# A change to a kernel

A Trainium2 kernel in raw Bass. Each change is traced through the code before it is run; then its result is given, and at the end why.

## The inputs

From the reference program:

~~~python
kernel_name = 'mk_conv_seq_d4_conv_nchw128_r2_268997'
~~~

The reference program's inputs, by name, type and shape:

~~~text
x: float32 [8, 64, 32, 32]
L0_conv_qkv_w: float32 [192, 64]
L0_conv_proj_w: float32 [64, 64]
L0_conv_attn_gn_g: float32 [64]
L0_conv_attn_gn_b: float32 [64]
L0_conv_he_dw_w: float32 [192, 1, 3, 3]
L0_conv_he_gn1_g: float32 [192]
L0_conv_he_gn1_b: float32 [192]
L0_conv_he_pw_w: float32 [192, 192]
L0_conv_he_gn2_g: float32 [192]
L0_conv_he_gn2_b: float32 [192]
L0_conv_alpha: float32 [1]
L0_conv_ffn_w1: float32 [128, 64]
L0_conv_ffn_gn1_g: float32 [128]
L0_conv_ffn_gn1_b: float32 [128]
L0_conv_ffn_w2: float32 [64, 128]
L0_conv_ffn_gn2_g: float32 [64]
L0_conv_ffn_gn2_b: float32 [64]
L1_conv_conv1_w: float32 [64, 64, 3, 3]
L1_conv_add1_w: float32 [64, 64, 3, 3]
L1_conv_bn1_g: float32 [64]
L1_conv_bn1_b: float32 [64]
L1_conv_conv2_w: float32 [64, 64, 3, 3]
L1_conv_add2_w: float32 [64, 64, 3, 3]
L1_conv_bn2_g: float32 [64]
L1_conv_bn2_b: float32 [64]
L2_conv_w1: float32 [64, 64, 3, 3]
L2_conv_w2: float32 [64, 64, 3, 3]
L2_conv_gamma1: float32 [64]
L2_conv_beta1: float32 [64]
L2_conv_mean1: float32 [64]
L2_conv_var1: float32 [64]
L2_conv_gamma2: float32 [64]
L2_conv_beta2: float32 [64]
L2_conv_mean2: float32 [64]
L2_conv_var2: float32 [64]
L3_conv_rb_w1: float32 [64, 64, 3, 3]
L3_conv_rb_b1: float32 [64]
L3_conv_rb_bn1: float32 [4, 64]
L3_conv_rb_w2: float32 [64, 64, 3, 3]
L3_conv_rb_b2: float32 [64]
L3_conv_rb_bn2: float32 [4, 64]
L3_conv_off_w: float32 [54, 64, 3, 3]
L3_conv_off_b: float32 [54]
L3_conv_dc_w: float32 [64, 64, 3, 3]
L3_conv_dc_b: float32 [64]
L3_conv_bn1: float32 [4, 64]
L3_conv_cv2_w: float32 [64, 64, 1, 1]
L3_conv_bn2: float32 [4, 64]
~~~

## The kernel

This version passes the check below. Parts that the changes do not touch are left out, as marked.

~~~python
from contextlib import ExitStack
import numpy as np
import concourse.bass as bass
from concourse import mybir
F32 = mybir.dt.float32
BF16 = mybir.dt.bfloat16
I32 = mybir.dt.int32
ALU = mybir.AluOpType
ACT = mybir.ActivationFunctionType
AX = mybir.AxisListType
ds = bass.ds
B, CH, H, W = 8, 64, 32, 32
HALVES = 2
NB = B // HALVES
PX = H * W
HP, WP = H + 2, W + 2
TAPS = 9
BANK = 512
NBANK = NB * PX // BANK
HW2 = H // 2
NTOK = HW2 * HW2
HEADS, HD = 8, 8
TOPK = NTOK // 2
ROUNDS = 3
AIM = TOPK - 4 * ROUNDS
STEP = 0.0085
TAKEN = -1.0e30
MAGIC = 12582912.0
LEVELS = 15.0
DG = 2
CG = CH // DG
TP = H + 2
NENT = TP * TP
# ... lines 34 to 38 left out
NJ, NI = 4, 16
# ... lines 40 to 66 left out
def constants():
# ... lines 68 to 72 left out
    c["ident"] = np.eye(128)
    c["mean8"] = (p[:, None] // 8 == p[None] // 8) / 8.0
    c["mean4"] = (p[:, None] // 4 == p[None] // 4) / 4.0
    c["sum8"] = (p[:, None] // 8 == p[None] // 8) * 1.0
    c["mean_pair"] = (pch[:, None] == pch[None]) / 2.0
# ... lines 78 to 83 stand in the diff
    c["adder_out"] = np.concatenate(one, 1)
    sign = np.ones((3, 3, NJ, NI))
    for q, chain in enumerate(CHAIN):
        for j in range(NJ):
            for tx in chain[1:]:
# ... lines 89 to 97 left out
    gx = x[:, :, None, None, None] + (k % 3 - 1)
    q = np.arange(HALVES)[None, :, None] * DG + np.arange(DG)
    full = (128, TILES, HALVES, DG, TAPS)
    c["grid_y"] = np.broadcast_to(gy, full).reshape(128, -1)
# ... lines 102 to 108 stand in the diff
    return ap.rearrange("(c one) -> c one", one=1)
class Stats:
    def __init__(self, sem, sb, name, m, ps):
        self.m, self.ps, self.n = m, ps, 0
# ... lines 113 to 115 left out
        self.mean, self.dev, self.var = (sb(name + x, [128, m]) for x in ("_mean", "_dev", "_var"))
        self.scale, self.bias = sb(name + "_scale", [128, m]), sb(name + "_bias", [128, m])
        self.eps = None
    def dve(self, v, m, gamma, beta, eps, n=0):
        mean, dev, var, scale, bias = (t[:, 0:m] for t in (self.mean, self.dev, self.var, self.scale, self.bias))
# ... lines 121 to 150 left out
def program(nc, A, C, out):
    tables = [nc.dram_tensor(f"neighbours{b}", [HALVES * DG * NENT, 4 * CG], F32).ap() for b in range(NB)]
    outer = ExitStack()
    with outer:
        def osb(n, s, d=F32):
            return outer.enter_context(nc.sbuf_tensor(n, s, d))
        K = {n: osb("c_" + n, [128, C[n].shape[1]]) for n in SMALL}
        X = osb("X", [128, NB * PX])
        XP = osb("XP", [128, NB, HP, WP])
        PS = outer.enter_context(nc.psum_tensor("PS", [128, NBANK, BANK], F32))
        P2 = osb("P2", [128, NB, HP, WP])
        RAW2 = osb("RAW2", [64, 2, 128, TAPS])
        BNV = osb("BNV", [128, 4])
        BV2 = osb("BV2", [128, 4, 2])
        BV3 = osb("BV3", [128, 4, 4])
        BIAS3 = osb("BIAS3", [128, 5])
        W1 = osb("W1", [128, TAPS, 128])
        W2 = osb("W2", [128, TAPS, 128], BF16)
        RAW1 = P2[0:64, :, :, :].rearrange("p b y x -> p (b y x)")[:, 0:4 * 128 * TAPS]\
# ... lines 170 to 181 left out
        def phase(fn, recycle=False):
            with ExitStack() as st:
                def sb(n, s, d=F32):
                    return st.enter_context(nc.sbuf_tensor(f"{fn.__name__}_{n}", s, d))
                def sem(n):
                    if recycle:
                        recycled.append(nc.alloc_semaphore(name=f"{fn.__name__}_{n}"))
                        return recycled[-1]
                    return st.enter_context(nc.semaphore(f"{fn.__name__}_{n}"))
                recycled = []
                fn(st, sb, sem)
                if recycle:
                    nc.clear_and_free_semaphores(recycled)
                    nc.all_engine_barrier()
# ... lines 196 to 198 left out
        HI = lay0.enter_context(nc.sbuf_tensor("HI", [128, 3, NB, HW2 + 2, HW2 + 2], F32))
# ... lines 200 to 206 left out
        DW = lay0.enter_context(nc.sbuf_tensor("DW", [128, 3, NB, HW2, HW2], F32))
        HE = lay0.enter_context(nc.sbuf_tensor("HE", [128, 3, TAPS], F32))
# ... lines 209 to 217 left out
        def asb(n, shape, d=F32):
            return atn.enter_context(nc.sbuf_tensor(n, shape, d))
        GROUPS = NB * HEADS
        qk_all = asb("qk", [128, 2, (NB + 1) * NTOK])
        VT = asb("VT", [128, NB * HALVES, HEADS, 2, HD + 1])
        VTf = VT[:, :, :, :, :].rearrange("p a b c d -> p (a b c d)")
        SUMS = asb("SUMS", [128, GROUPS, 2, 2, HD + 1])
        START = asb("START", [128, 4 * GROUPS])
        SLOPE = asb("SLOPE", [128, 4 * GROUPS])
        NEXT = asb("NEXT", [128, 4 * GROUPS])
        COUNT = asb("COUNT", [128, 4 * GROUPS])
        REDO = asb("REDO", [128, 1], I32)
        def attention(st, sb, sem):
# ... lines 231 to 251 left out
            row_sq = sb("row_sq", [128, 4 * GROUPS])
            nload, nraw, nvec = [0], [0], [0]
            rawx = sb("rawx", [64, 17, 128])
            with nc.Block() as blk:
                @blk.sync
                def _(sp):
                    def load(dst, src, done=loads):
                        sp.dma_start(dst, src).then_inc(done, 16)
                        (nload if done is loads else nvec)[0] += 16
# ... lines 261 to 278 left out
                    sp.wait_ge(vecs, nvec[0])
                    sp.wait_ge(loads, nload[0])
                @blk.scalar
                def _(a):
                    def load(dst, src):
                        a.dma_start(dst, src).then_inc(raws, 16)
                        nraw[0] += 16
# ... lines 286 to 293 left out
                    a.wait_ge(qk_ns, 1)
                    a.activation(sq[:, :, :].rearrange("p a f -> p (a f)"),
                                 PS[:, 0:4, :].rearrange("p a f -> p (a f)"), ACT.Sqrt).then_inc(qk_nrm, 1)
                    a.wait_ge(kt_ps, 1)
# ... lines 298 to 309 stand in the diff
                @blk.tensor
                def _(t):
                    t.wait_ge(loads, nload[0])
                    t.wait_ge(raws, nraw[0])
# ... lines 314 to 367 left out
                def _(v):
# ... lines 369 to 427 left out
                        v.tensor_scalar(KM[:, b, :], K["head"][:, :], ksum[:, b:b + 1], None, ALU.mult)
# ... lines 429 to 442 left out
                    for b in range(NB):
                        v.tensor_copy(by_group(START, b), by_tile(0, b))
                        v.tensor_copy(by_group(row_sq, b), by_tile(1, b))
                    v.drain()
                    v.tensor_tensor(COUNT[:, :], START[:, :], START[:, :], ALU.mult)
                    v.drain()
# ... lines 449 to 455 stand in the diff
                        v.tensor_copy(V12t[:, i, :, :], v0(n, NB))
# ... lines 457 to 475 stand in the diff
            WK = sb("WK", [128, 4, NTOK])
            E = sb("E", [128, 4, NTOK])
# ... lines 478 to 563 stand in the diff
                        for par in range(2):
                            b, hh = (g >> 3), (g & 7)
                            a.activation(stage[:, par, :, :], qk_all[:, 0, ds(b * NTOK, NTOK)]
                                         .rearrange("p (t n) -> p t n", t=2), ACT.Copy,
                                         scale=K["head"][:, ds(hh * 2 + par, 1)])
                        a.drain().then_inc(staged, 1)
                    def take_scores(g):
# ... lines 571 to 582 stand in the diff
                        a.drain()
                    def finish(g, left):
                        a.wait_ge(p_done, g + 1)
                        a.activation(flat(EW), flat(WK), ACT.Exp)
                        a.drain().then_inc(e_done, 1)
                        a.wait_ge(pt_ps, g + 1)
                        a.activation(flat(PT), PS[:, 2:4, :].rearrange("p a f -> p (a f)"), ACT.Copy).then_inc(pt_sb, 1)
                        if left >= 1:
                            exponentials(g + 1)
                        if left >= 2:
                            a.wait_ge(s_used, g + 2)
# ... lines 594 to 596 left out
                        a.wait_ge(o_ps, g + 1)
# ... lines 598 to 611 left out
                def _(t):
                    t.sem_inc(e_done, 1)
                    def scores(g):
                        t.wait_ge(staged, g + 1)
                        for par in range(2):
                            for nt in range(2):
                                mm = t.matmul(PS[:, par, NTOK * nt:NTOK * nt + NTOK], stage[:, par, nt, :],
                                              qk_all[:, 1, ds((g >> 3) * NTOK, NTOK)], start=True, stop=True)
                        mm.then_inc(s_ps, 1)
                    def turn(g):
                        t.wait_ge(e_done, g + 2)
                        for u in range(4):
                            for mt in range(2):
                                c = 256 * (u % 2) + 128 * mt
                                tok = slice(128 * mt, 128 * mt + 128)
                                t.matmul(PS[:, 2 + u // 2, c:c + 128], E[:, u, tok], K["ident"][:, :],
                                         start=True, stop=False)
                                mm = t.matmul(PS[:, 2 + u // 2, c:c + 128], EW[:, u, tok], minus[:, :],
                                              start=False, stop=True)
                        mm.then_inc(pt_ps, 1)
                    def values(g):
                        t.wait_ge(pt_sb, g + 1)
                        for par in range(2):
                            for nt in range(2):
                                u = 2 * par + nt
                                for mt in range(2):
                                    mm = t.matmul(PS[:, 4, D1 * u:D1 * u + D1], PT[:, u, 128 * mt:128 * mt + 128],
                                                  VTf[:, ds(g * 4 * D1 + (2 * par + mt) * D1, D1)],
                                                  start=(mt == 0), stop=(mt == 1))
                        mm.then_inc(o_ps, 1)
                    scores(0)
                    t.wait_ge(s_sb, 1)
                    scores(1)
                    with t.Fori(0, GROUPS - 2, 1) as g:
                        t.wait_ge(s_sb, g + 2)
                        scores(g + 2)
                        turn(g)
                        values(g)
# ... lines 650 to 658 stand in the diff
                        for u in range(4):
                            v.max(top[:, u, :], S[:, u, :])
                        v.drain()
                        for r in range(TOPK // 8):
# ... lines 663 to 666 left out
                            for u in range(4):
                                v.match_replace(out=WK[:, u, :], in_to_replace=top[:, u, :],
                                                in_values=(WK if r else S)[:, u, :], imm_value=TAKEN)
                            if r == 0:
# ... lines 671 to 740 stand in the diff
            phase(top_k_exact)
        def high_bands(st, sb, sem):
            at_ps, at_sb, pr_ps, o_done = (sem(n) for n in ("at_ps", "at_sb", "pr_ps", "o_done"))
            AO = sb("AO", [128, NB * NTOK])
# ... lines 745 to 762 left out
            with nc.Block() as blk:
                @blk.vector
                def _(v):
# ... lines 766 to 829 left out
                def _(a):
                    a.wait_ge(at_ps, 1)
                    a.activation(AO[:, :], PS[:, 0:2, :].rearrange("p a f -> p (a f)"), ACT.Copy).then_inc(at_sb, 1)
                    gn.act(a, 12)
                    a.wait_ge(silu_in, 1)
                    for m in range(12):
                        a.activation(act[:, m // NB, m % NB, :], dwf[:, m // NB, m % NB, :], ACT.Silu,
                                     scale=gn.scale[:, m:m + 1], bias=gn.bias[:, m:m + 1])
                    a.drain().then_inc(silu_done, 1)
                    gnp.act(a, NB)
                    gn.act(a, 12, n=1)
                @blk.tensor
                def _(t):
# ... lines 843 to 858 left out
                    flat = act[:, :, :, :].rearrange("p s b f -> p s (b f)")
# ... lines 860 to 866 left out
        phase(high_bands)
        atn.close()
        def feed_forward(st, sb, sem):
            f1 = sb("f1", [128, 2, NB * PX])
# ... lines 871 to 879 stand in the diff
                        if u >= 7:
                            t.wait_ge(f_sb, u - 6)
                        t.matmul(PS[:, u % 7, :], W0[:, 13 + u // 8, :], X[:, BANK * (u % 8):BANK * (u % 8) + BANK],
                                 start=True, stop=True).then_inc(f_ps, 1)
                    gn.pe(t, 8, K["mean8"][:, :])
                    t.wait_ge(f_sb, 16)
                    for k in range(NBANK):
                        t.wait_ge(gelu_done, k // 2 + 1)
                        if k >= 7:
                            t.wait_ge(r_sb, k - 6)
# ... lines 890 to 892 left out
                        mm.then_inc(r_ps, 1)
                    gn.pe(t, 4, K["mean4"][:, :], n=1)
                @blk.scalar
                def _(a):
                    for u in range(16):
                        a.wait_ge(f_ps, u + 1)
# ... lines 899 to 913 left out
                def _(v):
                    for u in range(16):
                        v.wait_ge(f_sb, u + 1)
# ... lines 917 to 921 left out
                    v.drain().then_inc(gelu_in, 1)
                    for k in range(NBANK):
                        v.wait_ge(r_sb, k + 1)
# ... lines 925 to 929 left out
                    for b in range(NB):
                        t = f2[:, PX * b:PX * b + PX]
                        v.tensor_scalar(t, t, gn.scale[:, b:b + 1], gn.bias[:, b:b + 1], ALU.mult, ALU.add)
                    v.drain()
# ... lines 934 to 939 stand in the diff
        lay0.close()
        lay1 = ExitStack()
        outer.enter_context(lay1)
        def l1(n, s):
            return lay1.enter_context(nc.sbuf_tensor(n, s, F32))
# ... lines 945 to 948 left out
        def block_weights(v, dst, ps9, masks, cols=CH):
            for h in range(HALVES):
                v.tensor_scalar(dst[:, :, 64 * h:64 * h + cols], ps9, K[masks][:, h:h + 1], None, ALU.mult)
        def adder_weights(st, sb, sem):
            loads, w_ps = sem("loads"), sem("w_ps")
            total = sb("total", [128, CH])
            sign, signed = sb("sign", [128, TAPS * CH]), sb("signed", [128, TAPS, CH])
            with nc.Block() as blk:
                @blk.sync
                def _(sp):
                    sp.dma_start(sign[:, :], C["adder_sign"]).then_inc(loads, 16)
                    sp.wait_ge(loads, 16)
                @blk.gpsimd
                def _(g):
                    g.wait_ge(w_ps, 4)
                    g.memset(P2[:, :, :, :], 0.0)
                    g.drain()
                @blk.tensor
                def _(t):
                    for q in range(4):
                        for tap in range(TAPS):
                            mm = t.matmul(PS[:, 2 * q + tap // 8, 64 * (tap % 8):64 * (tap % 8) + 64],
                                          RAW1[:, q, :, tap], K["ident"][0:64, 0:64], start=True, stop=True)
                        mm.then_inc(w_ps, 1)
                @blk.vector
                def _(v):
# ... lines 975 to 1072 left out
                ones = sb("ones", [128, 1])
# ... lines 1074 to 1078 left out
                s_ps, s_sb, normed, nat_ps, border = (sem(n) for n in ("s_ps", "s_sb", "normed", "nat_ps", "border"))
# ... lines 1080 to 1316 left out
            def turn(t, src):
                for tl in range(TILES):
                    mm = t.transpose(PS[:, 6 + tl // 4, 128 * (tl % 4):128 * (tl % 4) + 128],
                                     src[:, 128 * tl:128 * tl + 128], K["ident"][:, :])
                return mm
# ... lines 1322 to 1475 left out
                def _(g):
                    g.memset(AP[:, :, :, :], 0.0)
                    g.memset(WB[2][:, :, :], 0.0)
                    g.drain().then_inc(cleared, 1)
                    for th in range(NB * STEPS):
                        b, step = th // STEPS, th % STEPS
                        if step == 0:
                            g.wait_ge(indexed, b + 1)
                            g.wait_ge(stored[b], 16 * NSTORE)
                        if th >= RING:
                            g.wait_ge(used, th - RING + 1)
                        for k in range(GK):
                            g.indirect_dma_start(G[th % RING][:, k, :], None, tables[b],
                                                 bass.IndirectOffsetOnAxis(ap=IDX[:, b % 2, step, k:k + 1], axis=0))\
                             .then_inc(arrived[th % RING], 16)
                @blk.sync
                def _(sp):
                    def load(dst, src):
                        sp.dma_start(dst, src).then_inc(loads, 16)
# ... lines 1495 to 1648 left out
~~~

## The check

Each version is built for the chip and then run in the instruction-level simulator with its race detector on. The run must end, and the outputs must be finite and agree with the reference within bounds. A version can fail by a data race, a semaphore race, a deadlock, NaN or inf, wrong values, a read of memory that it has not written, or a refusal by the build. The simulator fills memory that was never written with NaN and refuses most reads of bytes that still belong to an earlier tile.

## Change 1, to the kernel above

~~~diff
--- before.py
+++ after.py
@@ -78,6 +78,7 @@
     c["half_nat"] = (half[:, None] == np.arange(2)[None]) * 1.0
     c["half_perm"] = (ph[:, None] == np.arange(2)[None]) * 1.0
     c["head"] = (p[:, None] // HD == np.arange(HALVES * HEADS)[None]) * 1.0
+    c["sub"] = ((p[:, None] % 32) // HD == np.arange(4)[None]) * 1.0
     slot = np.arange(32)
     one = [((slot[None] == NI * half[:, None] + i) * -2.0) for i in range(NI)]
     c["slots"] = np.tile(np.arange(8 * ROUNDS), 4)[None].repeat(128, 0)
@@ -102,7 +103,7 @@
     c["grid_x"] = np.broadcast_to(gx, full).reshape(128, -1)
     c["grid_base"] = np.broadcast_to((q * NENT + TP + 1)[None, :, :, :, None], full).reshape(128, -1)
     return {n: np.ascontiguousarray(a, dtype=np.float32) for n, a in c.items()}
-SMALL = ["ident", "mean8", "mean4", "sum8", "mean_pair", "half_nat", "half_perm", "head", "slots", "adder_out",
+SMALL = ["ident", "mean8", "mean4", "sum8", "mean_pair", "half_nat", "half_perm", "head", "sub", "slots", "adder_out",
          "adder_x", "to_nat"]
 GRIDS = ["grid_y", "grid_x", "grid_base"]
 def halves(ap):
@@ -298,12 +299,10 @@
                     a.activation(KT[:, :, :, :].rearrange("p b t c -> p (b t c)"),
                                  PS[:, 6:8, :].rearrange("p a f -> p (a f)"), ACT.Copy).then_inc(kt_sb, 1)
                     a.wait_ge(dev_in, 1)
-                    a.activation(SLOPE[:, :], row_sq[:, :], ACT.Sqrt,
-                                 scale=(STEP ** 2) / HD).then_inc(dev_done, 1)
+                    a.activation(SLOPE[:, :], row_sq[:, :], ACT.Sqrt, scale=STEP ** 2).then_inc(dev_done, 1)
                 @blk.gpsimd
                 def _(g):
                     g.memset(HI[:, :, :, :, :], 0.0)
-                    g.memset(XP[:, :, :, :], 0.0)
                     g.memset(BIAS3[:, :], 0.0)
                     g.memset(VT[:, :, :, :, :], 1.0)
                     g.drain().then_inc(ll_done, 1)
@@ -449,7 +448,7 @@
                     v.tensor_tensor(row_sq[:, :], row_sq[:, :], COUNT[:, :], ALU.subtract)
                     v.drain()
                     v.tensor_scalar(row_sq[:, :], row_sq[:, :], 0.0, None, ALU.max)
-                    v.tensor_scalar(START[:, :], START[:, :], float(HD) ** -0.5, None, ALU.mult)
+                    v.tensor_scalar(START[:, :], START[:, :], -1.0, None, ALU.mult)
                     v.drain().then_inc(dev_in, 1)
                     v.wait_ge(vecs, nvec[0])
                     for i, n in enumerate(("he_gn1_g", "he_gn1_b", "he_gn2_g", "he_gn2_b")):
@@ -457,19 +456,305 @@
                     for i, n in enumerate(("ffn_gn1_g", "ffn_gn1_b")):
                         v.tensor_copy(VFt[:, i, :, :], v0(n, NB))
                     v.wait_ge(dev_done, 1)
-                    v.scalar_tensor_tensor(out=START[:, :], in0=SLOPE[:, :], scalar=float(TOPK - AIM),
+                    v.scalar_tensor_tensor(out=START[:, :], in0=SLOPE[:, :], scalar=-float(TOPK - AIM),
                                            in1=START[:, :], op0=ALU.mult, op1=ALU.add)
                     v.drain()
-                    v.scalar_tensor_tensor(out=NEXT[:, :], in0=SLOPE[:, :], scalar=float(NTOK // 2 - AIM),
+                    v.scalar_tensor_tensor(out=NEXT[:, :], in0=SLOPE[:, :], scalar=-float(NTOK // 2 - AIM),
                                            in1=START[:, :], op0=ALU.mult, op1=ALU.add)
                     v.drain()
-                    v.tensor_scalar(SLOPE[:, :], SLOPE[:, :], 0.5, None, ALU.mult)
+                    v.tensor_scalar(SLOPE[:, :], SLOPE[:, :], -0.5, None, ALU.mult)
                     v.drain()
         phase(attention, recycle=True)
-        def attend(st, sb, sem, exact):
-            staged, s_ps, s_sb, s_used, e_done, p_done, pt_ps, pt_sb, o_ps, redo_in, redo_ps = (
-                sem(n) for n in ("staged", "s_ps", "s_sb", "s_used", "e_done", "p_done", "pt_ps", "pt_sb", "o_ps",
-                                 "redo_in", "redo_ps"))
+        def top_k(st, sb, sem):
+            queried, s_ps, counted, aimed, signed, e_sb, cut, chosen, turned, pt_sb, o_ps, o_sb = (
+                sem(n) for n in ("queried", "s_ps", "counted", "aimed", "signed", "e_sb", "cut", "chosen", "turned",
+                                 "pt_sb", "o_ps", "o_sb"))
+            ranked, checked, redo_in, redo_ps, ahead, zeroed, cleared, diag, dw_ps, dw_sb = (
+                sem(n) for n in ("ranked", "checked", "redo_in", "redo_ps", "ahead", "zeroed", "cleared", "diag",
+                                 "dw_ps", "dw_sb"))
+            D1 = HD + 1
+            CAND = 8 * ROUNDS
+            QM = sb("QM", [128, 4, NB * NTOK])
+            E = sb("E", [128, 2, 4, NTOK])
+            EP = sb("EP", [128, 2, 4, NTOK])
+            PT = sb("PT", [128, 4, NTOK])
+            WK = sb("WK", [128, 4, NTOK])
+            junk = sb("junk", [128, 4, NTOK])
+            sign = sb("sign", [128, 2, 4, NTOK])
+            above, over = sb("above", [128, 2, 4]), sb("over", [128, 2, 4])
+            nthr, need = sb("nthr", [128, 2, 4]), sb("need", [128, 4])
+            best = sb("best", [128, 2, 4, CAND + 1])
+            hot = sb("hot", [128, 2, 4, CAND])
+            picked = sb("picked", [128, 4, CAND])
+            kth = sb("kth", [128, GROUPS, 4])
+            after = sb("after", [128, GROUPS, 4, CAND])
+            later, missed = sb("later", [128, GROUPS * 4]), sb("missed", [128, GROUPS * 4])
+            n_missed, ones = sb("n_missed", [128, 1]), sb("ones", [128, 128])
+            zero = sb("zero", [128, HALVES * DG * NENT * CG // 128])
+            DIAG = XP[:, :, :, :].rearrange("p b y x -> p (b y x)")[:, 0:3 * TAPS * 128]\
+                .rearrange("p (s t c) -> p s t c", s=3, t=TAPS)
+            DWf = DW[:, :, :, :, :].rearrange("p s b y x -> p s (b y x)")
+            SUMSj = SUMS[:, :, :, :, :].rearrange("p (b a j) c n d -> p b a (j c) (n d)", b=NB, a=2)
+            slots = K["slots"][:, :].rearrange("p (u s) -> p u s", u=4)
+            pieces = [(s, k, tap) for s in range(3) for k in range(2) for tap in range(TAPS)]
+            SHARE = 2
+            def unit(t, g, u):
+                b, hh, par, nt = g // 8, g % 8, u // 2, u % 2
+                c = 32 * b + 2 * (hh + 8 * par) + nt
+                return t[:, c:c + 1]
+            def units(t, g):
+                b, hh = g // 8, g % 8
+                return t[:, 32 * b:32 * b + 32].rearrange("p (a j n) -> p a j n", a=2, n=2)[:, :, hh, :]
+            def pairs(t):
+                return t.rearrange("p (a n) -> p a n", a=2)
+            def scored(g):
+                return PS[:, 2 * (g % 2):2 * (g % 2) + 2, :].rearrange("p a (n f) -> p (a n) f", f=NTOK)
+            def flat(t):
+                return t.rearrange("p u n -> p (u n)")
+            def piece_of(g):
+                return pieces[SHARE * g:SHARE * g + SHARE]
+            with nc.Block() as blk:
+                @blk.gpsimd
+                def _(g):
+                    for s in range(3):
+                        for tap in range(TAPS):
+                            g.tensor_scalar(DIAG[:, s, tap, :], K["ident"][:, :], HE[:, s, tap:tap + 1], None, ALU.mult)
+                        g.drain().then_inc(diag, 1)
+                    g.memset(zero[:, :], 0.0)
+                    g.drain().then_inc(zeroed, 1)
+                    for n in range(GROUPS):
+                        g.wait_ge(ranked, n + 1)
+                        g.tensor_tensor(after[:, n, :, :], hot[:, n % 2, :, :], best[:, n % 2, :, 1:CAND + 1],
+                                        ALU.mult).then_inc(checked, 1)
+                @blk.sync
+                def _(sp):
+                    n = [0]
+                    def load(dst, src):
+                        sp.dma_start(dst, src).then_inc(ahead, 16)
+                        n[0] += 16
+                    for q, name in enumerate(("conv1_w", "add1_w", "conv2_w", "add2_w")):
+                        w = A["L1_conv_" + name].rearrange("o c ky kx -> o c (ky kx)")
+                        for h in range(HALVES):
+                            if q == 2:
+                                load(RAW1[:, q, :, :].rearrange("o (j h i) t -> o j h (i t)", j=NJ, h=2)[:, :, h],
+                                     w.rearrange("o (j i) t -> o j (i t)", i=NI))
+                            else:
+                                load(RAW1[:, q, 64 * h:64 * h + 64, :], w)
+                    for i, name in enumerate(("bn1_g", "bn1_b", "bn2_g", "bn2_b")):
+                        for j in range(NJ):
+                            for h in range(HALVES):
+                                r = 32 * j + NI * h
+                                load(BNV[r:r + NI, i:i + 1], halves(A["L1_conv_" + name][NI * j:NI * j + NI]))
+                    for h in range(HALVES):
+                        for i in range(2):
+                            load(RAW2[:, i, 64 * h:64 * h + 64, :],
+                                 A[f"L2_conv_w{i + 1}"].rearrange("o c ky kx -> o c (ky kx)"))
+                            for f, name in enumerate(("gamma", "beta", "mean", "var")):
+                                load(BV2[64 * h:64 * h + 64, f, i:i + 1], halves(A[f"L2_conv_{name}{i + 1}"]))
+                        for i, name in enumerate(("rb_bn1", "rb_bn2", "bn1", "bn2")):
+                            for f in range(4):
+                                load(BV3[64 * h:64 * h + 64, f, i:i + 1],
+                                     A["L3_conv_" + name][f:f + 1, :].rearrange("one c -> c one"))
+                        for i, name in ((0, "rb_b1"), (1, "rb_b2"), (2, "dc_b"), (4, "off_b")):
+                            m = A["L3_conv_" + name].shape[0]
+                            load(BIAS3[64 * h:64 * h + m, i:i + 1], halves(A["L3_conv_" + name]))
+                    sp.wait_ge(zeroed, 1)
+                    for table in tables:
+                        for part in table.rearrange("r f -> (r f)").rearrange("(n p f) -> n p f", n=4, p=128):
+                            sp.dma_start(part, zero[:, :]).then_inc(cleared, 16)
+                    sp.wait_ge(ahead, n[0])
+                    sp.wait_ge(cleared, 16 * 4 * NB)
+                @blk.tensor
+                def _(t):
+                    def scores(g):
+                        b, hh = g // 8, g % 8
+                        tok = slice(b * NTOK, b * NTOK + NTOK)
+                        if g >= 2:
+                            t.wait_ge(chosen, g - 1)
+                        for nt in range(2):
+                            for par in range(2):
+                                r = 64 * par + 32 * (hh // 4)
+                                o = b * NTOK + 128 * nt
+                                mm = t.matmul(PS[:, 2 * (g % 2) + par, NTOK * nt:NTOK * nt + NTOK],
+                                              QM[r:r + 32, hh % 4, o:o + 128], qk_all[r:r + 32, 1, tok],
+                                              start=True, stop=True)
+                        mm.then_inc(s_ps, 1)
+                    def turn(g):
+                        t.wait_ge(chosen, g + 1)
+                        if g:
+                            t.wait_ge(pt_sb, g)
+                        for u in range(4):
+                            for mt in range(2):
+                                c = 256 * (u % 2) + 128 * mt
+                                mm = t.transpose(PS[:, 4 + u // 2, c:c + 128], EP[:, g % 2, u, 128 * mt:128 * mt + 128],
+                                                 K["ident"][:, :])
+                        mm.then_inc(turned, 1)
+                    def values(g):
+                        b, hh = g // 8, g % 8
+                        t.wait_ge(pt_sb, g + 1)
+                        if g:
+                            t.wait_ge(o_sb, g)
+                        for par in range(2):
+                            for nt in range(2):
+                                u = 2 * par + nt
+                                for mt in range(2):
+                                    c = ((b * 16 + hh + 8 * par) * 2 + mt) * D1
+                                    mm = t.matmul(PS[:, 6, D1 * u:D1 * u + D1], PT[:, u, 128 * mt:128 * mt + 128],
+                                                  VTf[:, c:c + D1], start=(mt == 0), stop=(mt == 1))
+                        mm.then_inc(o_ps, 1)
+                    def depthwise(g):
+                        for s, k, tap in piece_of(g):
+                            if tap == 0:
+                                t.wait_ge(diag, s + 1)
+                                if s or k:
+                                    t.wait_ge(dw_sb, 2 * s + k)
+                            mm = t.matmul(PS[:, 7, :], DIAG[:, s, tap, :],
+                                          HI[:, s, 2 * k:2 * k + 2, tap // 3:tap // 3 + HW2, tap % 3:tap % 3 + HW2],
+                                          start=(tap == 0), stop=(tap == TAPS - 1))
+                            if tap == TAPS - 1:
+                                mm.then_inc(dw_ps, 1)
+                    t.wait_ge(queried, 1)
+                    scores(0)
+                    for g in range(GROUPS):
+                        if g + 1 < GROUPS:
+                            t.wait_ge(queried, min(g + 2, 4))
+                            scores(g + 1)
+                        if g:
+                            turn(g - 1)
+                            values(g - 1)
+                        depthwise(g)
+                    turn(GROUPS - 1)
+                    values(GROUPS - 1)
+                    t.wait_ge(redo_in, 1)
+                    t.matmul(PS[:, 4, 0:1], ones[:, :], n_missed[:, :], start=True, stop=True).then_inc(redo_ps, 1)
+                @blk.scalar
+                def _(a):
+                    def count_start(g):
+                        a.wait_ge(s_ps, g + 1)
+                        if g >= 2:
+                            a.wait_ge(aimed, g - 1)
+                        for u in range(4):
+                            a.activation(junk[:, u, :], scored(g)[:, u, :], ACT.Sign, bias=unit(START, g, u),
+                                         accum_out=above[:, g % 2, u:u + 1])
+                        a.drain().then_inc(counted, 1)
+                    def count_aim(g):
+                        a.wait_ge(aimed, g + 1)
+                        if g >= 2:
+                            a.wait_ge(cut, g - 1)
+                        for u in range(4):
+                            a.activation(sign[:, g % 2, u, :], scored(g)[:, u, :], ACT.Sign,
+                                         bias=nthr[:, g % 2, u:u + 1], accum_out=over[:, g % 2, u:u + 1])
+                        a.drain().then_inc(signed, 1)
+                    def exponentials(g):
+                        if g >= 2:
+                            a.wait_ge(chosen, g - 1)
+                        a.activation(flat(E[:, g % 2]), PS[:, 2 * (g % 2):2 * (g % 2) + 2, :]
+                                     .rearrange("p a f -> p (a f)"), ACT.Exp, scale=float(HD) ** -0.5).then_inc(e_sb, 1)
+                    def weights(g):
+                        a.wait_ge(turned, g + 1)
+                        if g:
+                            a.wait_ge(o_ps, g)
+                        a.activation(flat(PT[:, :, :]), PS[:, 4:6, :].rearrange("p a f -> p (a f)"),
+                                     ACT.Copy).then_inc(pt_sb, 1)
+                    def sums(g):
+                        b, hh = g // 8, g % 8
+                        a.wait_ge(o_ps, g + 1)
+                        a.activation(SUMSj[:, b, :, hh, :], PS[:, 6, 0:4 * D1].rearrange("p (a m) -> p a m", a=2),
+                                     ACT.Copy).then_inc(o_sb, 1)
+                    def take_depthwise(g):
+                        for s, k, tap in piece_of(g):
+                            if tap == TAPS - 1:
+                                a.wait_ge(dw_ps, 2 * s + k + 1)
+                                a.activation(DWf[:, s, BANK * k:BANK * k + BANK], PS[:, 7, :],
+                                             ACT.Copy).then_inc(dw_sb, 1)
+                    count_start(0)
+                    count_aim(0)
+                    exponentials(0)
+                    for g in range(GROUPS):
+                        if g + 1 < GROUPS:
+                            count_start(g + 1)
+                        if g:
+                            weights(g - 1)
+                        if g + 1 < GROUPS:
+                            count_aim(g + 1)
+                            exponentials(g + 1)
+                        if g:
+                            sums(g - 1)
+                        take_depthwise(g)
+                    weights(GROUPS - 1)
+                    sums(GROUPS - 1)
+                    a.drain()
+                @blk.vector
+                def _(v):
+                    def aim(g):
+                        v.wait_ge(counted, g + 1)
+                        v.tensor_tensor(pairs(nthr[:, g % 2]), pairs(above[:, g % 2]), units(SLOPE, g), ALU.mult)
+                        v.drain()
+                        v.tensor_tensor(pairs(nthr[:, g % 2]), pairs(nthr[:, g % 2]), units(NEXT, g), ALU.add)
+                        v.drain().then_inc(aimed, 1)
+                    def best8(g, r):
+                        for u in range(4):
+                            v.max(best[:, g % 2, u, 8 * r + 1:8 * r + 9], WK[:, u, :])
+                        v.drain()
+                    def strike(g, r):
+                        for u in range(4):
+                            v.match_replace(out=WK[:, u, :], in_to_replace=best[:, g % 2, u, 8 * r + 1:8 * r + 9],
+                                            in_values=WK[:, u, :], imm_value=TAKEN)
+                    def select(g):
+                        v.wait_ge(signed, g + 1)
+                        v.scalar_tensor_tensor(out=WK[:, :, :], in0=sign[:, g % 2], scalar=TAKEN, in1=scored(g),
+                                               op0=ALU.mult, op1=ALU.min)
+                        v.tensor_scalar(need[:, :], over[:, g % 2], -0.5, None, ALU.mult)
+                        if g >= 2:
+                            v.wait_ge(checked, g - 1)
+                        v.tensor_scalar(best[:, g % 2, :, 0], nthr[:, g % 2], -1.0, None, ALU.mult)
+                        v.drain().then_inc(cut, 1)
+                        best8(g, 0)
+                        strike(g, 0)
+                        v.tensor_tensor(hot[:, g % 2], slots, need[:, :].unsqueeze(2).broadcast_to([128, 4, CAND]),
+                                        ALU.is_equal)
+                        v.drain()
+                        best8(g, 1)
+                        strike(g, 1)
+                        if g + 1 < GROUPS:
+                            aim(g + 1)
+                        else:
+                            v.drain()
+                        best8(g, 2)
+                        v.sem_inc(ranked, 1)
+                        v.tensor_tensor(picked[:, :, :], hot[:, g % 2], best[:, g % 2, :, 0:CAND], ALU.mult)
+                        v.drain()
+                        v.tensor_reduce(kth[:, g, :], picked[:, :, :], AX.X, ALU.add)
+                        v.drain()
+                        v.wait_ge(e_sb, g + 1)
+                        if g >= 2:
+                            v.wait_ge(turned, g - 1)
+                        for u in range(4):
+                            v.scalar_tensor_tensor(out=EP[:, g % 2, u, :], in0=scored(g)[:, u, :],
+                                                   scalar=kth[:, g, u:u + 1], in1=E[:, g % 2, u, :],
+                                                   op0=ALU.is_ge, op1=ALU.mult)
+                        v.drain().then_inc(chosen, 1)
+                    for i in range(4):
+                        v.tensor_scalar(QM[:, i, :], qk_all[:, 0, 0:NB * NTOK], K["sub"][:, i:i + 1], None, ALU.mult)
+                        v.drain().then_inc(queried, 1)
+                    aim(0)
+                    for g in range(GROUPS):
+                        select(g)
+                    v.memset(ones[:, :], 1.0)
+                    v.wait_ge(checked, GROUPS)
+                    v.tensor_reduce(later[:, :], after[:, :, :, :].rearrange("p g u s -> p (g u) s"), AX.X, ALU.add)
+                    v.drain()
+                    v.tensor_tensor(missed[:, :], later[:, :], kth[:, :, :].rearrange("p g u -> p (g u)"), ALU.is_ge)
+                    v.drain()
+                    v.tensor_reduce(n_missed[:, :], missed[:, :], AX.X, ALU.add)
+                    v.drain().then_inc(redo_in, 1)
+                    v.wait_ge(redo_ps, 1)
+                    v.tensor_scalar(REDO[:, :], PS[:, 4, 0:1], 1.0, None, ALU.min)
+                    v.drain()
+        phase(top_k)
+        def top_k_exact(st, sb, sem):
+            staged, s_ps, s_sb, s_used, e_done, p_done, pt_ps, pt_sb, o_ps = (
+                sem(n) for n in ("staged", "s_ps", "s_sb", "s_used", "e_done", "p_done", "pt_ps", "pt_sb", "o_ps"))
             D1 = HD + 1
             stage = sb("stage", [128, 2, 2, 128])
             S = sb("S", [128, 4, NTOK])
@@ -478,86 +763,18 @@
             EW = sb("EW", [128, 4, NTOK])
             minus = sb("minus", [128, 128])
             PT = sb("PT", [128, 4, NTOK])
-            IND = sb("IND", [128, 4, NTOK])
-            signs = sb("signs", [128, 4, NTOK])
-            above = sb("above", [128, 4])
-            thr, neg = sb("thr", [128, 4]), sb("neg", [128, 4])
-            cnt, need = sb("cnt", [128, 4]), sb("need", [128, 4])
-            spare = sb("spare", [128, 4, 8 * ROUNDS])
             top = sb("top", [128, 4, 8])
             mark = sb("mark", [128, 2])
-            missed = sb("missed", [128, 4 * GROUPS])
-            n_missed = sb("n_missed", [128, 1])
-            ones = sb("ones", [128, 128])
-            if not exact:
-                ahead, zeroed, cleared = sem("ahead"), sem("zeroed"), sem("cleared")
-                zero = sb("zero", [128, HALVES * DG * NENT * CG // 128])
-                part = sb("part", [128, 3, NB, HW2, HW2])
             SUMSf = SUMS[:, :, :, :, :].rearrange("p g a n d -> p (g a n d)")
             def flat(t):
                 return t[:, :, :].rearrange("p u n -> p (u n)")
             with nc.Block() as blk:
-                if exact:
-                    @blk.sync
-                    def _(sp):
-                        sp.drain()
-                    @blk.gpsimd
-                    def _(g):
-                        g.drain()
-                else:
-                    @blk.gpsimd
-                    def _(g):
-                        g.memset(zero[:, :], 0.0)
-                        g.drain().then_inc(zeroed, 1)
-                        for tap in range(TAPS):
-                            for s in range(3):
-                                g.tensor_scalar((part if tap else DW)[:, s],
-                                                HI[:, s, :, tap // 3:tap // 3 + HW2, tap % 3:tap % 3 + HW2],
-                                                HE[:, s, tap:tap + 1], None, ALU.mult)
-                            g.drain()
-                            if tap:
-                                g.tensor_tensor(DW[:, :, :, :, :].rearrange("p s b y x -> p (s b y x)"),
-                                                DW[:, :, :, :, :].rearrange("p s b y x -> p (s b y x)"),
-                                                part[:, :, :, :, :].rearrange("p s b y x -> p (s b y x)"), ALU.add)
-                                g.drain()
-                    @blk.sync
-                    def _(sp):
-                        n = [0]
-                        def load(dst, src):
-                            sp.dma_start(dst, src).then_inc(ahead, 16)
-                            n[0] += 16
-                        for q, name in enumerate(("conv1_w", "add1_w", "conv2_w", "add2_w")):
-                            w = A["L1_conv_" + name].rearrange("o c ky kx -> o c (ky kx)")
-                            for h in range(HALVES):
-                                if q == 2:
-                                    load(RAW1[:, q, :, :].rearrange("o (j h i) t -> o j h (i t)", j=NJ, h=2)[:, :, h],
-                                         w.rearrange("o (j i) t -> o j (i t)", i=NI))
-                                else:
-                                    load(RAW1[:, q, 64 * h:64 * h + 64, :], w)
-                        for i, name in enumerate(("bn1_g", "bn1_b", "bn2_g", "bn2_b")):
-                            for j in range(NJ):
-                                for h in range(HALVES):
-                                    r = 32 * j + NI * h
-                                    load(BNV[r:r + NI, i:i + 1], halves(A["L1_conv_" + name][NI * j:NI * j + NI]))
-                        for h in range(HALVES):
-                            for i in range(2):
-                                load(RAW2[:, i, 64 * h:64 * h + 64, :],
-                                     A[f"L2_conv_w{i + 1}"].rearrange("o c ky kx -> o c (ky kx)"))
-                                for f, name in enumerate(("gamma", "beta", "mean", "var")):
-                                    load(BV2[64 * h:64 * h + 64, f, i:i + 1], halves(A[f"L2_conv_{name}{i + 1}"]))
-                            for i, name in enumerate(("rb_bn1", "rb_bn2", "bn1", "bn2")):
-                                for f in range(4):
-                                    load(BV3[64 * h:64 * h + 64, f, i:i + 1],
-                                         A["L3_conv_" + name][f:f + 1, :].rearrange("one c -> c one"))
-                            for i, name in ((0, "rb_b1"), (1, "rb_b2"), (2, "dc_b"), (4, "off_b")):
-                                m = A["L3_conv_" + name].shape[0]
-                                load(BIAS3[64 * h:64 * h + m, i:i + 1], halves(A["L3_conv_" + name]))
-                        sp.wait_ge(zeroed, 1)
-                        for table in tables:
-                            for part in table.rearrange("r f -> (r f)").rearrange("(n p f) -> n p f", n=4, p=128):
-                                sp.dma_start(part, zero[:, :]).then_inc(cleared, 16)
-                        sp.wait_ge(ahead, n[0])
-                        sp.wait_ge(cleared, 16 * 4 * NB)
+                @blk.sync
+                def _(sp):
+                    sp.drain()
+                @blk.gpsimd
+                def _(g):
+                    g.drain()
                 @blk.scalar
                 def _(a):
                     def queries(g):
@@ -571,12 +788,6 @@
                         a.wait_ge(s_ps, g + 1)
                         a.activation(flat(S), PS[:, 0:2, :].rearrange("p a f -> p (a f)"), ACT.Copy,
                                      scale=float(HD) ** -0.5)
-                        if not exact:
-                            a.activation(neg[:, :], START[:, ds(g * 4, 4)], ACT.Copy, scale=-1.0)
-                            a.drain()
-                            for u in range(4):
-                                a.activation(signs[:, u, :], S[:, u, :], ACT.Sign, bias=neg[:, u:u + 1],
-                                             accum_out=above[:, u:u + 1])
                         a.drain().then_inc(s_sb, 1)
                     def exponentials(g):
                         a.activation(flat(E), flat(S), ACT.Exp)
@@ -650,9 +861,6 @@
                     for g in (GROUPS - 2, GROUPS - 1):
                         turn(g)
                         values(g)
-                    if not exact:
-                        t.wait_ge(redo_in, 1)
-                        t.matmul(PS[:, 5, 0:1], ones[:, :], n_missed[:, :], start=True, stop=True).then_inc(redo_ps, 1)
                 @blk.vector
                 def _(v):
                     def take_all(g):
@@ -671,70 +879,18 @@
                                 v.drain().then_inc(s_used, 1)
                             else:
                                 v.drain()
-                    def take_above(g):
-                        v.tensor_tensor(cnt[:, :], above[:, :], SLOPE[:, ds(g * 4, 4)], ALU.mult)
-                        v.drain()
-                        v.tensor_tensor(thr[:, :], NEXT[:, ds(g * 4, 4)], cnt[:, :], ALU.add)
-                        v.drain()
-                        for u in range(4):
-                            v.tensor_scalar(IND[:, u, :], S[:, u, :], thr[:, u:u + 1], 0.0, ALU.is_ge, ALU.add,
-                                            accum_out=cnt[:, u:u + 1])
-                        v.drain()
-                        v.tensor_scalar(need[:, :], cnt[:, :], -1.0, float(TOPK), ALU.mult, ALU.add)
-                        v.tensor_copy(COUNT[:, ds(g * 4, 4)], cnt[:, :])
-                        v.wait_ge(e_done, g + 1)
-                        v.scalar_tensor_tensor(out=flat(WK), in0=flat(IND), scalar=TAKEN, in1=flat(S),
-                                               op0=ALU.mult, op1=ALU.add)
-                        v.drain().then_inc(s_used, 1)
-                        for u in range(4):
-                            v.max(top[:, u, :], WK[:, u, :])
-                        v.tensor_tensor(spare[:, :, :], K["slots"][:, :].rearrange("p (u s) -> p u s", u=4),
-                                        need[:, :].unsqueeze(2).broadcast_to([128, 4, 8 * ROUNDS]), ALU.is_ge)
-                        v.drain()
-                        for r in range(ROUNDS):
-                            if r:
-                                for u in range(4):
-                                    v.max(top[:, u, :], WK[:, u, :])
-                                v.drain()
-                            v.scalar_tensor_tensor(out=top[:, :, :], in0=spare[:, :, 8 * r:8 * r + 8], scalar=TAKEN,
-                                                   in1=top[:, :, :], op0=ALU.mult, op1=ALU.add)
-                            v.drain()
-                            for u in range(4):
-                                v.match_replace(out=WK[:, u, :], in_to_replace=top[:, u, :],
-                                                in_values=WK[:, u, :], imm_value=TAKEN)
-                            v.drain()
                     def select(g):
                         v.wait_ge(s_sb, g + 1)
                         v.memset(mark[:, 0:1], 0.0)
-                        if exact:
-                            v.wait_ge(e_done, g + 1)
-                            v.memset(mark[:, 1:2], 0.0)
-                            take_all(g)
-                        else:
-                            take_above(g)
+                        v.wait_ge(e_done, g + 1)
+                        v.memset(mark[:, 1:2], 0.0)
+                        take_all(g)
                         v.sem_inc(p_done, 1)
                     v.tensor_scalar(minus[:, :], K["ident"][:, :], -1.0, None, ALU.mult)
                     v.drain()
                     with v.Fori(0, GROUPS // 2, 1) as pair:
                         select(pair * 2)
                         select(pair * 2 + 1)
-                    if not exact:
-                        v.memset(ones[:, :], 1.0)
-                        v.tensor_scalar(missed[:, :], COUNT[:, :], float(TOPK), None, ALU.is_gt)
-                        v.tensor_scalar(COUNT[:, :], COUNT[:, :], float(TOPK - 8 * ROUNDS), None, ALU.is_lt)
-                        v.drain()
-                        v.tensor_tensor(missed[:, :], missed[:, :], COUNT[:, :], ALU.add)
-                        v.drain()
-                        v.tensor_reduce(n_missed[:, :], missed[:, :], AX.X, ALU.add)
-                        v.drain().then_inc(redo_in, 1)
-                        v.wait_ge(redo_ps, 1)
-                        v.tensor_scalar(REDO[:, :], PS[:, 5, 0:1], 1.0, None, ALU.min)
-                        v.drain()
-        def top_k(st, sb, sem):
-            attend(st, sb, sem, exact=False)
-        phase(top_k)
-        def top_k_exact(st, sb, sem):
-            attend(st, sb, sem, exact=True)
         redo = nc.values_load(REDO[0:1, 0:1], min_val=0, max_val=1,
                               skip_runtime_bounds_check_because="the chip computes it as min(count, 1)")
         with nc.If(redo):
@@ -871,9 +1027,13 @@
             f2 = sb("f2", [128, NB * PX])
             st6 = sb("st6", [128, 16, 6])
             gn = Stats(sem, sb, "gn", 8, PS[:, 7, :])
-            f_ps, f_sb, gelu_in, gelu_done, r_ps, r_sb = (sem(n) for n in ("f_ps", "f_sb", "gelu_in", "gelu_done",
-                                                                          "r_ps", "r_sb"))
+            f_ps, f_sb, gelu_in, gelu_done, r_ps, r_sb, padded = (
+                sem(n) for n in ("f_ps", "f_sb", "gelu_in", "gelu_done", "r_ps", "r_sb", "padded"))
             with nc.Block() as blk:
+                @blk.gpsimd
+                def _(g):
+                    g.memset(XP[:, :, :, :], 0.0)
+                    g.drain().then_inc(padded, 1)
                 @blk.tensor
                 def _(t):
                     for u in range(16):
@@ -934,6 +1094,7 @@
                     v.scalar_tensor_tensor(out=X[:, :], in0=f2[:, :], scalar=0.1, in1=X[:, :], op0=ALU.mult,
                                            op1=ALU.add)
                     v.drain()
+                    v.wait_ge(padded, 1)
                     v.tensor_copy(XPin, X4)
                     v.drain()
         phase(feed_forward)
~~~

### Trace

1. Hunks in order.
- Constants: new `c["sub"]` [128,4], added to `SMALL`.
- `attention`: SLOPE scale loses `/HD`, the `XP` memset goes, and START, NEXT and SLOPE change sign.
- `attend(exact=False)` becomes a new `top_k`: 22 semaphores, PSUM banks 0-7, new buffers, DIAG laid over XP, depthwise on the tensor queue.
- `top_k_exact`: keeps only the exact path.
- `feed_forward`: gpsimd memset of XP, semaphore `padded`, a vector wait before `XPin`.

2. Sign algebra. START was m/√8 + slope·12 (TOPK 128, AIM 116). It is now -(m + slope·12) on raw scores, used as `bias=unit(START, g, u)`, so Sign(score - start) is formed. `nthr = above·SLOPE + NEXT` with both negated gives minus the old threshold in raw units. `over` = 2·cnt - 256, so `need = -over/2` = 128 - cnt, as before. The exponential carries `scale=float(HD) ** -0.5`. Consistent.

3. Does the head numbering agree? New head = hh + 8·par, on rows 64·par + 8·hh. For hh=5, par=1 the rows are 104..111; `r` = 96 and sub index 1 masks 8..15 of the block, which are the same rows. `unit` column 32b+2·head+nt equals the old 4·(8b+head//2)+2·(head%2)+nt. VT offset `((b*16+head)*2+mt)*D1` equals the old one. `SUMSj` maps a=head//8, (j c)=head%8 over 36- and 18-element strides that merge. All agree, with row starts 0/32/64/96, which the Trainium skill's TensorE page allows. Both operands start at the same r.

4. Selection. `WK = min(sign·-1e30, score)` gives -1e30 above the threshold and the exact score below. Slot 0 of `best` is thr, slots 1..24 the next maxima. need=0 picks thr, need=5 picks the fifth. need=30, a negative need, or a half-integer from a zero sign makes hot empty, kth=0 and later=0, so `is_ge` counts a miss and the exact path runs. A tie with the next value also counts. Slots 1:25 are all written by `best8` r=0,1,2 before `ranked`. No NaN source.

5. Scores banks. `scores(g+1)` waits chosen ≥ g, so select(g-1), last user of that bank pair, is done; select had waited e_sb ≥ g, which covers the scalar reads. For g=1, scores(2) waits chosen 1 and overwrites banks 0,1. Different row tiles in one group write different banks (par), and the same bank changes row tile only after `chosen`. Closed.

6. Scalar double buffers. count_start(g+1) waits aimed ≥ g, so `above` is free. count_aim(g+1) waits cut ≥ g, and select(g-1) reads `sign` and `over` before that drain. `exponentials(g+1)` waits chosen ≥ g before overwriting E. `nthr[(g+1)%2]` is rewritten by aim(g+1), after signed g and select(g-1) have finished with it. `EP` is overwritten after turned ≥ g-1. `best` slot 0 is written after checked ≥ g-1, so gpsimd is done with g-2; `hot` is written later still. Closed.

7. Vector queue. strike(0), then `hot`, drain, best8(1), strike(1), then aim(g+1), which drains, or the `else` drain, then best8(2) with a drain and `sem_inc(ranked, 1)`. picked, kth and EP are each separated by drains. Closed.

8. Does anything order `exponentials(g)` against the vector's read `in1=scored(g)`? Scalar posts `signed` and at once reads banks 0,1 for g=0, while vector, released by signed 1, reads the same banks. Nothing orders them. No bytes are changed, so this is no conflict over data. The PSUM page of the Trainium skill counts two reads from different engines on one bank as a collision on the chip. Whether the simulator's detector treats read against read as a fault is not printed. This stays an open risk.

9. Other banks. turn(g) on 4,5 waits pt_sb ≥ g; values(g) on 6 waits o_sb ≥ g and pt_sb ≥ g+1; weights(g) overwrites PT after o_ps ≥ g. The closing matmul in bank 4 follows values(31), which waited pt_sb 32, so the copy out is done.

10. Depthwise: 54 pieces, two per g, ending at g=26. At g=4 come tap 8 of (0,0), dw_ps=1, then tap 0 of (0,1), waiting dw_sb 1. Scalar must get through count_start(5), weights(3), count_aim(5), exponentials(5), sums(3). These need scores(5), turn(3), values(3), all issued before depthwise(4), and aim(5) in select(4), which needs counted 6 and signed 5. No cycle. Last trips: count_start(31) runs in scalar trip 30; scores(31) is issued in tensor trip 30 before turn(29). Trip 31 leaves weights(31) for turn(31). Closed.

11. Depthwise data: DIAG takes 3456 of XP's 4624 elements. `diag` s+1 precedes the first tap of s. The moving window 2×16×16 = 512 fills bank 7, and start is set only at tap 0 with no other group in that bank. DWf receives 512 columns per k, 1024 per s. HI and HE come from the attention phase, as the removed gpsimd code read them.

12. XP afterwards: interior and border are zeroed in `feed_forward` and `v.wait_ge(padded, 1)` stands before `v.tensor_copy(XPin, X4)`. Lines left out might use XP between; none printed does. `queried` reaches min(g+2,4), so QM slice (g+1)%4 is ready before scores(g+1).

13. Operands: gpsimd instructions touch only SBUF. Each new vector instruction has at most one PSUM tensor input. `after` on gpsimd is written once per n and read after checked 32.

14. Space. New phase: QM 16384, E+EP+sign 24576, PT+WK+junk 12288, after 12288, zero 4624, remainder about 4 KiB: near 74 KB against about 50 KB before. Printed resident tensors come to near 124 KB. W0 and several left-out lines are not sized, so the total cannot be formed; roughly 14 KB is left for them below 208 KiB. A build refusal stays possible.

15. `top_k_exact` uses only stage, S, E, WK, EW, minus, PT, top and mark; the names removed are not used in its printed body. It recomputes SUMS in the old layout, which step 3 showed equal.

16. Weighing: no certain fault. The open risks are the shared read of step 8 and the unseen space of step 14. The riskiest new access is the rewrite of a score bank pair by `scores(g+1)`, closed by `t.wait_ge(chosen, g - 1)` together with the vector's `v.wait_ge(e_sb, g + 1)`. The forecast is a pass.

Verdict before the run: it passes the check (chance of passing: 68 in 100).

### Result

The version failed with a data race.

~~~text
PsumBankConflict: PSUM bank conflict (core 0): Activation READ(PS) and the earlier DVE READ(PS) both use PSUM bank 0, partitions 0-31, and nothing orders them: the earlier instruction is DVE instruction #70 and engine Activation is only synchronized with DVE instructions through #69.
Prior Instruction I-2178 : DVE TensorScalarPtr wait:S[top_k_signed]>=1 out=[dt.float32@top_k_WK_set:[[1024, 128], [1, 1024]]] in=[dt.float32@top_k_sign_set:[[2048, 128], [1, 1024]], -1000000000000000000000000000000, dt.float32@PS_set:[[4096, 128], [1, 1024]]] op0=AluOpType.mult reverse0=False op1=AluOpType.min reverse1=False apply_transpose=False is_tensor_scalar_addr=False is_scalar_tensor_tensor=True is_tensor_tensor_scan=False negate_second_output=False 
Current Instruction I-1496 : ACT Activation out=[dt.float32@top_k_E_set:[[2048, 128], [1, 1024]]] in=[dt.float32@PS_set:[[4096, 128], [1, 1024]], 0, 0.3535533905932738, 0] func=ActivationFunctionType.Exp  update:S[top_k_e_sb]++1
~~~

## Trying a fix

Step 8 found this fault. I-1496 is `exponentials(0)` reading PS bank 0; I-2178, DVE #70, is the WK read in `select(0)`, released by `top_k_signed`. Activation is synchronized only through #69. The exponential needs a wait on `cut`, posted after that read.

~~~diff
--- before.py
+++ after.py
@@ -649,4 +649,5 @@
                         if g >= 2:
                             a.wait_ge(chosen, g - 1)
+                        a.wait_ge(cut, g + 1)
                         a.activation(flat(E[:, g % 2]), PS[:, 2 * (g % 2):2 * (g % 2) + 2, :]
                                      .rearrange("p a f -> p (a f)"), ACT.Exp, scale=float(HD) ** -0.5).then_inc(e_sb, 1)
~~~

`cut` reaches g + 1 after the WK read of `select(g)`, and the later EP read already waits for `e_sb`, so both vector reads are ordered against the exponential. Before `cut`, `select(g)` needs only `signed`, posted earlier on the scalar queue, and `checked`, so no cycle forms. No buffer or semaphore is added. A fault hidden behind this one, in numbers or left-out uses of XP, remains the main risk. Chance of passing: 85 in 100.

The patched version passed the check.

The pass confirms that `a.wait_ge(cut, g + 1)` orders the reported reads; the patched version was not run on a chip. It cures the fault and gives up the overlap of the exponential with the `WK` read. The forecast's "needs only `signed`" and `checked` leaves out the queue: `select(g - 1)` must finish first, with its waits for `counted`, `e_sb` and `turned`. Moving the vector's `e_sb` wait ahead of the `WK` read would also order the two reads.

## Why change 1 failed

The deciding rule is in the message and in the Trainium skill's PSUM page: two engines may not be on one bank and quadrant at once, read against read included. Before the change the vector worked on `S`, an SBUF copy, and only the scalar engine read the scores in PSUM. A chip would be harmed whenever the reads overlap: that page measured status 1004 and wrong data in colliding reads.

The trace in hindsight. Step 8 found the exact pair and then let it go. It wrote "No bytes are changed, so this is no conflict over data" and left open only whether the detector would object. The PSUM page it cited says that colliding readers mostly get wrong data, and the result files the conflict as a data race. That rule called for a forecast of failure. Step 16 said "no certain fault" and named the rewrite by `scores(g+1)` as the riskiest access; that rewrite is indeed ordered.

The other risk, the space in step 14, is settled for the check's build: the patched version keeps the same buffers and passed. The byte counts listed there for the new phase's buffers, and the 54 depthwise pieces of step 10, recount correctly.

To carry over. When a change makes a second engine read PSUM, check that each pair of reads by different engines on one bank and quadrant is ordered by a semaphore or a chain of them, as strictly as a read against a write.
